# Ordering of the softmax-denominator accumulator across attention units in the fused attention and FFN kernel

A Trainium2 kernel in raw Bass for eight cores, reviewed for correctness before it was run.

## The reference

~~~python
import numpy as np
import jax
import jax.numpy as jnp
def _softmax(x, axis=-1):
    return jax.nn.softmax(x, axis=axis)
def _gelu(x):
    return jax.nn.gelu(x, approximate=True)
def _silu(x):
    return jax.nn.silu(x)
def _sigmoid(x):
    return jax.nn.sigmoid(x)
def _layernorm(x, axis=-1, eps=1e-5):
    m = jnp.mean(x, axis=axis, keepdims=True)
    v = jnp.var(x, axis=axis, keepdims=True)
    return (x - m) / jnp.sqrt(v + eps)
def _scatter_add(tgt, idx, src, axis=0):
    return tgt.at[idx].add(src)
def _segment_sum(src, seg, n):
    return jax.ops.segment_sum(src, seg, n)
kernel_name = 'mk_prb_d1_jaxref_1024_b75b6d'
def setup_inputs(seed: int = 0):
    np.random.seed(seed)
    _w = jnp.asarray
    def _L0_attn_setup():
        import jax, jax.numpy as jnp
        import numpy as np
        import math
        E = 1024
        H = 16
        D = 32
        DEPTH = 12
        LAMBDA_INIT = 0.8 - 0.6 * math.exp(-0.3 * DEPTH)
        B, T = (4, 1024)
        EPS = 1e-05
        key = jax.random.key(seed)
        ks = jax.random.split(key, 10)
        s = 0.02
        return {'x': jax.random.normal(ks[0], (B, T, E), jnp.float32), 'Wq': jax.random.normal(ks[1], (E, E), jnp.float32) * s, 'Wk': jax.random.normal(ks[2], (E, E), jnp.float32) * s, 'Wv': jax.random.normal(ks[3], (E, E), jnp.float32) * s, 'Wo': jax.random.normal(ks[4], (E, E), jnp.float32) * s, 'lambda_q1': jax.random.normal(ks[5], (D,), jnp.float32) * 0.1, 'lambda_k1': jax.random.normal(ks[6], (D,), jnp.float32) * 0.1, 'lambda_q2': jax.random.normal(ks[7], (D,), jnp.float32) * 0.1, 'lambda_k2': jax.random.normal(ks[8], (D,), jnp.float32) * 0.1, 'g': jnp.ones((2 * D,), jnp.float32)}
    _L0_attn_in = _L0_attn_setup()
    def _L0_ffn_setup():
        import jax, jax.numpy as jnp
        import numpy as np
        D_IN, D_HID = (1024, 4096)
        def _ternary(key, shape):
            return jax.random.randint(key, shape, -1, 2).astype(jnp.float32)
        def _tlin(x, w, s):
            return jnp.einsum('bsi,oi->bso', x, w) * s
        key = jax.random.key(seed)
        ks = jax.random.split(key, 12)
        inv = lambda fan: 1.0 / np.sqrt(fan).astype(np.float32)
        return {'x': jax.random.normal(ks[0], (4, 2048, D_IN), dtype=jnp.float32), 'w1_w': _ternary(ks[1], (D_HID, D_IN)), 'w1_s': jax.random.uniform(ks[2], (D_HID,), dtype=jnp.float32) * inv(D_IN), 'w2_w': _ternary(ks[3], (D_HID, D_IN)), 'w2_s': jax.random.uniform(ks[4], (D_HID,), dtype=jnp.float32) * inv(D_IN), 'h1_w': _ternary(ks[5], (D_HID, D_HID)), 'h1_s': jax.random.uniform(ks[6], (D_HID,), dtype=jnp.float32) * inv(D_HID), 'h2_w': _ternary(ks[7], (D_HID, D_HID)), 'h2_s': jax.random.uniform(ks[8], (D_HID,), dtype=jnp.float32) * inv(D_HID), 'w3_w': _ternary(ks[9], (D_IN, D_HID)), 'w3_s': jax.random.uniform(ks[10], (D_IN,), dtype=jnp.float32) * inv(D_HID)}
    _L0_ffn_in = _L0_ffn_setup()
    _d = {
        "L0_attn_x": _L0_attn_in["x"],
        "L0_attn_Wq": _L0_attn_in["Wq"],
        "L0_attn_Wk": _L0_attn_in["Wk"],
        "L0_attn_Wv": _L0_attn_in["Wv"],
        "L0_attn_Wo": _L0_attn_in["Wo"],
        "L0_attn_lambda_q1": _L0_attn_in["lambda_q1"],
        "L0_attn_lambda_k1": _L0_attn_in["lambda_k1"],
        "L0_attn_lambda_q2": _L0_attn_in["lambda_q2"],
        "L0_attn_lambda_k2": _L0_attn_in["lambda_k2"],
        "L0_attn_g": _L0_attn_in["g"],
        "L0_ffn_w1_w": _L0_ffn_in["w1_w"],
        "L0_ffn_w1_s": _L0_ffn_in["w1_s"],
        "L0_ffn_w2_w": _L0_ffn_in["w2_w"],
        "L0_ffn_w2_s": _L0_ffn_in["w2_s"],
        "L0_ffn_h1_w": _L0_ffn_in["h1_w"],
        "L0_ffn_h1_s": _L0_ffn_in["h1_s"],
        "L0_ffn_h2_w": _L0_ffn_in["h2_w"],
        "L0_ffn_h2_s": _L0_ffn_in["h2_s"],
        "L0_ffn_w3_w": _L0_ffn_in["w3_w"],
        "L0_ffn_w3_s": _L0_ffn_in["w3_s"],
    }
    _x0 = _d["L0_attn_x"]
    _d["L0_attn_x"] = jax.random.normal(jax.random.fold_in(jax.random.key(seed), 1), (4, 4096, 1024), dtype=_x0.dtype)
    del _x0
    return _d
def reference(L0_attn_x, L0_attn_Wq, L0_attn_Wk, L0_attn_Wv, L0_attn_Wo, L0_attn_lambda_q1, L0_attn_lambda_k1, L0_attn_lambda_q2, L0_attn_lambda_k2, L0_attn_g, L0_ffn_w1_w, L0_ffn_w1_s, L0_ffn_w2_w, L0_ffn_w2_s, L0_ffn_h1_w, L0_ffn_h1_s, L0_ffn_h2_w, L0_ffn_h2_s, L0_ffn_w3_w, L0_ffn_w3_s):
    def _L0_attn_ref(x, Wq, Wk, Wv, Wo, lambda_q1, lambda_k1, lambda_q2, lambda_k2, g):
        import jax, jax.numpy as jnp
        import numpy as np
        import math
        E = 1024
        H = 16
        D = 32
        DEPTH = 12
        LAMBDA_INIT = 0.8 - 0.6 * math.exp(-0.3 * DEPTH)
        B, T = (4, 1024)
        EPS = 1e-05
        b, t, _ = x.shape
        scaling = D ** (-0.5)
        q = (x @ Wq.T).reshape(b, t, 2 * H, D).transpose(0, 2, 1, 3) * scaling
        k = (x @ Wk.T).reshape(b, t, 2 * H, D).transpose(0, 2, 1, 3)
        v = (x @ Wv.T).reshape(b, t, H, 2 * D).transpose(0, 2, 1, 3)
        aw = jnp.einsum('bhqd,bhkd->bhqk', q, k)
        aw = jnp.nan_to_num(aw)
        aw = jax.nn.softmax(aw.astype(jnp.float32), axis=-1).astype(q.dtype)
        lam1 = jnp.exp(jnp.sum(lambda_q1 * lambda_k1))
        lam2 = jnp.exp(jnp.sum(lambda_q2 * lambda_k2))
        lam = lam1 - lam2 + LAMBDA_INIT
        aw = aw.reshape(b, H, 2, t, t)
        aw = aw[:, :, 0] - lam * aw[:, :, 1]
        attn = jnp.einsum('bhqk,bhkd->bhqd', aw, v)
        attn = attn * jax.lax.rsqrt(jnp.mean(attn * attn, axis=-1, keepdims=True) + EPS) * g
        attn = attn * (1.0 - LAMBDA_INIT)
        attn = attn.transpose(0, 2, 1, 3).reshape(b, t, H * 2 * D)
        return attn @ Wo.T
    def _L0_ffn_ref(x, w1_w, w1_s, w2_w, w2_s, h1_w, h1_s, h2_w, h2_s, w3_w, w3_s):
        import jax, jax.numpy as jnp
        import numpy as np
        D_IN, D_HID = (1024, 4096)
        def _ternary(key, shape):
            return jax.random.randint(key, shape, -1, 2).astype(jnp.float32)
        def _tlin(x, w, s):
            return jnp.einsum('bsi,oi->bso', x, w) * s
        h = jax.nn.silu(_tlin(x, w1_w, w1_s)) * _tlin(x, w2_w, w2_s)
        h = jax.nn.gelu(_tlin(h, h1_w, h1_s), approximate=False)
        h = jax.nn.gelu(_tlin(h, h2_w, h2_s), approximate=False)
        return _tlin(h, w3_w, w3_s)
    x = L0_attn_x
    xn = _layernorm(x, axis=-1)
    x = x + _L0_attn_ref(xn, L0_attn_Wq, L0_attn_Wk, L0_attn_Wv, L0_attn_Wo, L0_attn_lambda_q1, L0_attn_lambda_k1, L0_attn_lambda_q2, L0_attn_lambda_k2, L0_attn_g) + _L0_ffn_ref(xn, L0_ffn_w1_w, L0_ffn_w1_s, L0_ffn_w2_w, L0_ffn_w2_s, L0_ffn_h1_w, L0_ffn_h1_s, L0_ffn_h2_w, L0_ffn_h2_s, L0_ffn_w3_w, L0_ffn_w3_s)
    return x
~~~

## The kernel before

This version failed with a data race:

~~~text
RaceCondition: Single-core race (core 0)
WRITE(acc) without proper synchronization with prior op READ(acc) which is DVE instruction #878, but this WRITE is only synchronized with DVE instructions through #877.
Prior Instruction I-31774 : DVE TensorTensor out=[dt.bfloat16@accb_set:[[2048, 128], [1, 2048]]] in=[dt.float32@acc_set:[[2048, 128], [1, 2048]], dt.bfloat16@e1_set:[[2048, 128], [1, 2048]]] op=AluOpType.add  update:S[s_dve]++1
Current Instruction I-31778 : DVE TensorTensor out=[dt.float32@acc_set:[[2048, 128], [1, 2048]]] in=[dt.bfloat16@e2_set:[[2048, 128], [1, 2048]], dt.bfloat16@e0_set:[[2048, 128], [1, 2048]]] op=AluOpType.add  update:S[s_dve]++1
~~~

~~~python
import math
import contextlib
import numpy as np
import concourse.bass as bass
import concourse.mybir as mybir
from concourse.bass_utils import run_bass_kernel_spmd
F32 = mybir.dt.float32
BF16 = mybir.dt.bfloat16
AF = mybir.ActivationFunctionType
OP = mybir.AluOpType
AX = mybir.AxisListType.X
SEQ, OWN, DM = 4096, 2048, 1024
NG = 8
NQC = 4
NKT = 32
QT = 512
LAMBDA_INIT = 0.8 - 0.6 * math.exp(-0.3 * 12)
ONE_M_LI = 1.0 - LAMBDA_INIT
QK_SCALE = 32.0 ** -0.25
EPS = 1e-5
Z_SHIFT = 40
TAIL_FILL = 110
GELU_BATCH = 4
GELU_BOOST = 12
class Sem:
    __slots__ = ("h", "n")
    def __init__(self, h):
        self.h = h
        self.n = 0
class Lane:
    def __init__(self, name, sem):
        self.name = name
        self.sem = sem
        self.q = []
        self.passed = {}
    def _waits(self, after):
        out = []
        for tok in after:
            if tok is None:
                continue
            s, v = tok
            if v <= 0 or self.passed.get(id(s), 0) >= v:
                continue
            self.passed[id(s)] = v
            out.append((s, v))
        return out
    def op(self, fn, after=(), mark=True):
        waits = self._waits(after)
        if mark:
            self.sem.n += 1
        self.q.append((waits, fn, (self.sem, 1) if mark else None))
        return (self.sem, self.sem.n) if mark else None
    def dma(self, fn, sem, after=()):
        waits = self._waits(after)
        sem.n += 16
        self.q.append((waits, fn, (sem, 16)))
        return (sem, sem.n)
    def hold(self, after):
        waits = self._waits(after)
        if waits:
            self.q.append((waits, None, None))
    def body(self):
        def run(eng):
            for waits, fn, inc in self.q:
                for s, v in waits:
                    eng.wait_ge(s.h, v)
                if fn is None:
                    continue
                ins = fn(eng)
                if inc is not None:
                    ins.then_inc(inc[0].h, inc[1])
        return run
class Ring:
    def __init__(self, aps, sems=None):
        self.aps = aps
        self.sems = sems
        self.free = [() for _ in aps]
        self.i = -1
    def take(self):
        self.i = (self.i + 1) % len(self.aps)
        return self.i, self.aps[self.i], self.free[self.i]
def build():
    nc = bass.Bass("TRN2", target_bir_lowering=False)
    D = nc.dram_tensor
    x_d = D("x", [SEQ, DM], F32, kind="ExternalInput").ap()
    wq_d = D("wqm", [128, 8192], F32, kind="ExternalInput").ap()
    wk_d = D("wkm", [2, 128, 4096], F32, kind="ExternalInput").ap()
    wv_d = D("wvm", [2, 128, 4096], F32, kind="ExternalInput").ap()
    wo_d = D("wom", [2, 128, 4096], F32, kind="ExternalInput").ap()
    w12_d = D("w12m", [16, 128, 4096], F32, kind="ExternalInput").ap()
    h1_d = D("h1m", [32, 128, 4096], F32, kind="ExternalInput").ap()
    h2_d = D("h2m", [32, 128, 4096], F32, kind="ExternalInput").ap()
    w3_d = D("w3m", [8, 128, 4096], F32, kind="ExternalInput").ap()
    sc_d = D("scales", [128, 128], F32, kind="ExternalInput").ap()
    w3s_d = D("w3sb", [128, 1024], F32, kind="ExternalInput").ap()
    g_d = D("g128", [128, 1], F32, kind="ExternalInput").ap()
    lv_d = D("lamvec", [128, 128], F32, kind="ExternalInput").ap()
    out_d = D("out", [OWN, DM], F32, kind="ExternalOutput").ap()
    k_s = D("k_scr", [8, 128, 4096], BF16, kind="Internal").ap()
    v_s = D("v_scr", [8, 128, 4096], BF16, kind="Internal").ap()
    q_s = D("q_scr", [8, 128, 2048], BF16, kind="Internal").ap()
    a_s = D("a_scr", [3, 128, 16384], BF16, kind="Internal").ap()
    f_s = D("f_scr", [OWN, DM], F32, kind="Internal").ap()
    stack = contextlib.ExitStack()
    def sem(n):
        return Sem(stack.enter_context(nc.semaphore(n)))
    def sems(n, k):
        return [sem(f"{n}{i}") for i in range(k)]
    pe = Lane("tensor", sem("s_pe"))
    act = Lane("scalar", sem("s_act"))
    dve = Lane("vector", sem("s_dve"))
    pool = Lane("gpsimd", sem("s_pool"))
    sp = Lane("sync", sem("s_sp"))
    def A(n, s, d):
        return nc.alloc_sbuf_tensor(n, s, d).ap()
    identb = A("identb", [128, 128], BF16)
    band = A("band", [128, 160], BF16)
    halves = A("halves", [128, 128], BF16)
    ones64 = A("ones64", [128, 64], BF16)
    ones16 = A("ones16", [16, 128], F32)
    ident16 = A("ident16", [16, 16], F32)
    diag16 = A("diag16", [16, 16], F32)
    epsb = A("epsb", [128, 1], F32)
    zshb = A("zshb", [128, 1], F32)
    scl = A("scl", [128, 128], F32)
    s1s, s2s, h1s, h2s = (scl[:, 32 * i:32 * (i + 1)] for i in range(4))
    g128 = A("g128s", [128, 1], F32)
    g128s = A("g128sc", [128, 1], F32)
    lvs = A("lvs", [128, 128], F32)
    lmt = A("lmt", [128, 72], F32)
    lamb = A("lamb", [128, 1], F32)
    biasb = A("biasb", [128, 16], F32)
    kmx = A("kmx", [16, 8], F32)
    qmx = A("qmx", [16, 4], F32)
    mx2 = A("mx2", [16, 4], F32)
    kbuf = [A(f"kb{i}", [128, 2048], BF16) for i in range(2)]
    vbuf = [A(f"vb{i}", [128, 2048], BF16) for i in range(2)]
    qbuf = [A(f"qb{i}", [128, 512], BF16) for i in range(2)]
    wbuf = [A(f"wb{i}", [128, 4096], BF16) for i in range(5)]
    bufX = A("bufX", [128, 16384], BF16)
    wring = Ring(wbuf, sems("s_w", 5))
    def fetch_w(src):
        i, ap, free = wring.take()
        tok = pool.dma(lambda e, d=ap, s=src: e.dma_start(d, s), wring.sems[i], free)
        wring.free[i] = ()
        return i, ap, tok
    def drop_w(i, tok):
        wring.free[i] = (tok,)
    s_c = sems("s_c", 4)
    chain = [None]
    def fill(fn):
        chain[0] = pool.op(fn, [chain[0]])
        return chain[0]
    fill(lambda e: e.memset(identb, 0.0))
    t_id = fill(lambda e: e.affine_select(
        out=identb, in_=identb, compare_op=OP.not_equal, fill=1.0, base=0,
        pattern=[[-1, 128]], channel_multiplier=1))
    t_epsb = fill(lambda e: e.memset(epsb, EPS))
    wv = [fetch_w(wv_d[0]), fetch_w(wv_d[1])]
    wk = [fetch_w(wk_d[0]), fetch_w(wk_d[1])]
    s_wq = sem("s_wq")
    t_wq = pool.dma(lambda e: e.dma_start(bufX[:, 0:8192], wq_d), s_wq)
    fill(lambda e: e.memset(band, 0.0))
    fill(lambda e: e.memset(band[0:64, 32:33], 1.0))
    t_band = fill(lambda e: e.memset(band[64:128, 33:34], 1.0))
    fill(lambda e: e.memset(halves, 0.0))
    fill(lambda e: e.memset(halves[0:64, 0:64], 1.0))
    fill(lambda e: e.memset(halves[64:128, 64:128], 1.0))
    fill(lambda e: e.memset(ones64, 1.0))
    fill(lambda e: e.memset(ones16, 1.0))
    fill(lambda e: e.memset(zshb, Z_SHIFT * math.log(2.0)))
    fill(lambda e: e.memset(ident16, 0.0))
    t_const = fill(lambda e: e.affine_select(
        out=ident16, in_=ident16, compare_op=OP.not_equal, fill=1.0, base=0,
        pattern=[[-1, 16]], channel_multiplier=1))
    t_scl = pool.dma(lambda e: e.dma_start(scl, sc_d), s_c[0])
    t_g = pool.dma(lambda e: e.dma_start(g128, g_d), s_c[1])
    t_lv = pool.dma(lambda e: e.dma_start(lvs, lv_d), s_c[2])
    top = contextlib.ExitStack()
    xn_own = top.enter_context(nc.sbuf_tensor("xn_own", [128, 16384], BF16)).ap()
    ph1 = contextlib.ExitStack()
    def S1(n, s, d):
        return ph1.enter_context(nc.sbuf_tensor(n, s, d)).ap()
    xoth = [S1(f"xoth{i}", [128, 4096], BF16) for i in range(2)]
    xt = Ring([S1(f"xt{i}", [128, 1024], F32) for i in range(4)], sems("s_xt", 4))
    xnb = Ring([S1(f"xnb{i}", [128, 1024], BF16) for i in range(3)])
    stg = Ring([S1(f"stg{i}", [128, 4096], BF16) for i in range(3)], sems("s_stg", 3))
    sqb = Ring([S1(f"sqb{i}", [128, 512], BF16) for i in range(4)])
    lnst = Ring([S1(f"lnst{i}", [128, 18], F32) for i in range(4)])
    pstat = [ph1.enter_context(nc.psum_tensor(f"pstat{i}", [128, 512], F32)).ap()
             for i in range(2)]
    ptr = Ring([ph1.enter_context(nc.psum_tensor(f"ptr{i}", [128, 512], F32)).ap().bitcast(BF16)
                for i in range(2)])
    ppj = Ring([ph1.enter_context(nc.psum_tensor(f"ppj{i}", [128, 512], F32)).ap()
                for i in range(4)])
    def own_blk(b):
        return xn_own[:, 4096 * b:4096 * (b + 1)]
    blk_tok = [[None] * 4 for _ in range(8)]
    oth_free = [(), ()]
    tiles = {}
    def ln_a(j):
        i, xap, free = xt.take()
        t_x = sp.dma(lambda e: e.dma_start(xap, x_d[128 * j:128 * (j + 1), :]), xt.sems[i], free)
        _, st, stfree = lnst.take()
        t0 = dve.op(lambda e: e.bn_stats(st[:, 0:6], xap[:, 0:512]), [t_x, *stfree])
        t1 = dve.op(lambda e: e.bn_stats(st[:, 6:12], xap[:, 512:1024]))
        t2 = dve.op(lambda e: e.bn_aggr(st[:, 12:14], st[:, 0:12]), [t1])
        t3 = act.op(lambda e: e.activation(st[:, 14:15], st[:, 13:14], AF.Ln, bias=epsb,
                                           scale=1.0), [t2, t_epsb])
        t4 = act.op(lambda e: e.activation(st[:, 15:16], st[:, 14:15], AF.Exp, scale=-0.5), [t3])
        tiles[j] = (i, xap, lnst.i, st, t4)
    def ln_b(j):
        i, xap, si, st, t_rs = tiles.pop(j)
        b, tt = divmod(j, 4)
        _, nb, nfree = xnb.take()
        t_n = dve.op(lambda e: e.tensor_scalar(nb, xap, st[:, 12:13], st[:, 15:16],
                                               OP.subtract, OP.mult), [t_rs, *nfree])
        xt.free[i] = (t_n,)
        lnst.free[si] = (t_n,)
        pi, pt, pfree = ptr.take()
        for c in range(8):
            t_t = pe.op(lambda e, c=c: e.transpose(pt[:, 128 * c:128 * (c + 1)],
                                                   nb[:, 128 * c:128 * (c + 1)], identb),
                        [t_n, t_id, *pfree] if c == 0 else (), mark=(c == 7))
        xnb.free[xnb.i] = (t_t,)
        dst = own_blk(b) if b < 4 else xoth[b % 2]
        wfree = oth_free[b % 2] if b >= 4 else ()
        t_e = act.op(lambda e: e.activation(
            dst.rearrange("p (c t) -> p c t", c=8)[:, :, 128 * tt:128 * (tt + 1)],
            pt.rearrange("p (c t) -> p c t", c=8), AF.Copy), [t_t, *wfree])
        ptr.free[pi] = (t_e,)
        blk_tok[b][tt] = t_e
    def ln_steps():
        for j in range(32):
            if j == 0:
                ln_a(0)
            if j + 1 < 32:
                ln_a(j + 1)
            ln_b(j)
            yield
    lns = ln_steps()
    stores = []
    stat_free = [(), ()]
    w_last = {}
    def proj_block(b):
        blk = (own_blk(b) if b < 4 else xoth[b % 2]).rearrange("p (c t) -> p c t", c=8)
        groups = []
        v_groups = [("v", tt, dh) for tt in range(4) for dh in range(2)]
        k_groups = [("k", g, 0) for g in range(8)]
        q_groups = [("q", g, 0) for g in range(8)] if b < 4 else []
        groups = v_groups + k_groups + q_groups if b == 0 else k_groups + q_groups + v_groups
        every = len(groups) // 4
        st_tiles = {}
        late = []
        def stage(kind):
            if kind not in st_tiles:
                i, ap, free = stg.take()
                st_tiles[kind] = (i, ap, free)
            return st_tiles[kind]
        def emit_stat(kind, g, sq_i, t_sq):
            p = pstat[0] if kind == "k" else pstat[1]
            sf = stat_free[0 if kind == "k" else 1]
            t = pe.op(lambda e: e.matmul(p, band[:, 32 - 2 * g:160 - 2 * g], sqb.aps[sq_i],
                                         start=(g == 0), stop=(g == 7)),
                      [t_sq, t_band, *(sf if g == 0 else ())])
            sqb.free[sq_i] = (t,)
            if g == 7:
                dst = kmx[:, b:b + 1] if kind == "k" else qmx[:, b:b + 1]
                t_r = dve.op(lambda e: e.reduce_max(dst, p[0:16, :], axis=AX), [t])
                stat_free[0 if kind == "k" else 1] = (t_r,)
                w_last["mx"] = t_r
        for n, (kind, a, dh) in enumerate(groups):
            pi, pp, pfree = ppj.take()
            toks = blk_tok[b] if kind != "v" else [blk_tok[b][a]]
            wt = {"k": [wk[0][2], wk[1][2]], "v": [wv[0][2], wv[1][2]], "q": [t_wq]}[kind]
            for ic in range(8):
                if kind == "v":
                    lhs = blk[:, ic, 128 * a:128 * (a + 1)]
                    o = 1024 * (ic % 4) + 512 * dh
                    rhs = wv[ic // 4][1][:, o:o + 512]
                else:
                    o = 1024 * (ic % 4) + 128 * a
                    lhs = (wk[ic // 4][1][:, o:o + 128] if kind == "k"
                           else bufX[:, 1024 * ic + 128 * a:1024 * ic + 128 * (a + 1)])
                    rhs = blk[:, ic, :]
                t_mm = pe.op(lambda e, lhs=lhs, rhs=rhs, ic=ic, pp=pp: e.matmul(
                    pp, lhs, rhs, start=(ic == 0), stop=(ic == 7)),
                    [*toks, *wt, *pfree] if ic == 0 else (), mark=(ic == 7))
            w_last[kind] = t_mm
            si, sap, sfree = stage(kind)
            if kind == "v":
                dst = sap.rearrange("p (g t d) -> p g t d", g=8, t=4)[:, 4 * dh:4 * dh + 4, a, :]
                t_e = dve.op(lambda e, dst=dst, pp=pp: e.tensor_copy(
                    dst, pp.rearrange("p (g d) -> p g d", g=4)), [t_mm, *sfree])
                ppj.free[pi] = (t_e,)
            else:
                dst = sap[:, 512 * a:512 * (a + 1)]
                t_e = act.op(lambda e, dst=dst, pp=pp: e.activation(dst, pp, AF.Copy,
                                                                    scale=QK_SCALE),
                             [t_mm, *sfree])
                ppj.free[pi] = (t_e,)
                _, sq, sqfree = sqb.take()
                t_sq = dve.op(lambda e, sq=sq, dst=dst: e.tensor_mul(sq, dst, dst),
                              [t_e, *sqfree])
                late.append((kind, a, sqb.i, t_sq))
            last_of = {"k": 7, "q": 7}.get(kind)
            if (kind == "v" and a == 3 and dh == 1) or a == last_of:
                if kind == "v":
                    t_s = sp.dma(lambda e, sap=sap: e.dma_start(
                        v_s[:, :, 512 * b:512 * (b + 1)].rearrange("g p t -> p g t"),
                        sap.rearrange("p (g t) -> p g t", g=8)), stg.sems[si], [t_e])
                else:
                    dd = k_s if kind == "k" else q_s
                    t_s = sp.dma(lambda e, sap=sap, dd=dd: e.dma_start(
                        dd[:, :, 512 * b:512 * (b + 1)].rearrange("g p t -> p g t"),
                        sap.rearrange("p (g t) -> p g t", g=8)), stg.sems[si], [t_e])
                stg.free[si] = (t_s,)
                stores.append(t_s)
            if len(late) > 2:
                emit_stat(*late.pop(0))
            if n % every == every - 1:
                next(lns, None)
        for x in late:
            emit_stat(*x)
        if b >= 4:
            oth_free[b % 2] = (w_last["k"], w_last["v"])
    for _ in range(4):
        next(lns)
    for b in range(8):
        proj_block(b)
    for kind, ws in (("v", wv), ("k", wk)):
        for w in ws:
            drop_w(w[0], w_last[kind])
    t = dve.op(lambda e: e.reduce_max(mx2[:, 0:1], kmx, axis=AX), [w_last["mx"]])
    t = dve.op(lambda e: e.reduce_max(mx2[:, 1:2], qmx, axis=AX))
    t = dve.op(lambda e: e.tensor_add(mx2[:, 2:3], mx2[:, 0:1], mx2[:, 1:2]), [t])
    t = dve.op(lambda e: e.tensor_single_scalar(mx2[:, 3:4], mx2[:, 2:3], -0.5, OP.mult), [t])
    t = dve.op(lambda e: e.tensor_scalar(diag16, ident16, mx2[:, 3:4], None, OP.mult),
               [t, t_const])
    pb = pstat[0][:, 0:16]
    t = pe.op(lambda e: e.matmul(pb, ones16, diag16, start=True, stop=True),
              [t, *stat_free[0]])
    t_bias = dve.op(lambda e: e.tensor_copy(biasb, pb), [t])
    t = dve.op(lambda e: e.tensor_mul(lmt[:, 0:32], lvs[:, 0:32], lvs[:, 32:64]), [t_lv])
    t2 = dve.op(lambda e: e.tensor_mul(lmt[:, 32:64], lvs[:, 64:96], lvs[:, 96:128]))
    t = dve.op(lambda e: e.reduce_sum(lmt[:, 64:65], lmt[:, 0:32], axis=AX), [t2])
    t = dve.op(lambda e: e.reduce_sum(lmt[:, 65:66], lmt[:, 32:64], axis=AX))
    t = act.op(lambda e: e.activation(lmt[:, 66:68], lmt[:, 64:66], AF.Exp), [t])
    t = dve.op(lambda e: e.tensor_sub(lmt[:, 68:69], lmt[:, 66:67], lmt[:, 67:68]), [t])
    t_lam = dve.op(lambda e: e.tensor_single_scalar(lamb, lmt[:, 68:69], LAMBDA_INIT, OP.add),
                   [t])
    t_gs = act.op(lambda e: e.activation(g128s, g128, AF.Copy, scale=ONE_M_LI), [t_g])
    ppj_last = [x for f in ppj.free for x in f]
    ptr_last = [x for f in ptr.free for x in f]
    ph1.close()
    ph2 = contextlib.ExitStack()
    t0b = [ph2.enter_context(nc.sbuf_tensor(f"t0b{i}", [128, 1024], F32)).ap() for i in range(2)]
    astg = Ring([ph2.enter_context(nc.sbuf_tensor(f"astg{i}", [128, 1536], BF16)).ap()
                 for i in range(3)], sems("s_as", 3))
    pM = [ph2.enter_context(nc.psum_tensor(f"pM{i}", [128, 1024], F32)).ap() for i in range(4)]
    pM_free = [(t_bias, *stat_free[1]), tuple(ptr_last), tuple(ppj_last), tuple(ppj_last)]
    t0_free = [tuple(stores), tuple(stores)]
    a_tok = [None] * 32
    a_stores = []
    s_k, s_v, s_q = sems("s_k", 2), sems("s_v", 2), sems("s_q", 2)
    units = [(qc, g) for qc in range(NQC) for g in range(NG)]
    k_free, v_free, q_free = [(), ()], [(), ()], [(), ()]
    k_tok, v_tok, q_tok = {}, {}, {}
    def load_k(n):
        u, hf = divmod(n, 2)
        if u >= len(units):
            return
        g = units[u][1]
        k_tok[n] = sp.dma(lambda e: e.dma_start(kbuf[n % 2], k_s[g][:, 2048 * hf:2048 * (hf + 1)]),
                          s_k[n % 2], [*stores, *k_free[n % 2]])
    def load_v(n):
        u, hf = divmod(n, 2)
        if u >= len(units):
            return
        g = units[u][1]
        v_tok[n] = sp.dma(lambda e: e.dma_start(vbuf[n % 2], v_s[g][:, 2048 * hf:2048 * (hf + 1)]),
                          s_v[n % 2], [*stores, *v_free[n % 2]])
    def load_q(u):
        if u >= len(units):
            return
        qc, g = units[u]
        q_tok[u] = sp.dma(lambda e: e.dma_start(qbuf[u % 2], q_s[g][:, QT * qc:QT * (qc + 1)]),
                          s_q[u % 2], [*stores, *q_free[u % 2]])
    load_q(0)
    load_k(0)
    load_v(0)
    load_k(1)
    load_v(1)
    load_q(1)
    w12 = None
    for ot in range(32):
        if ot % 2 == 0:
            w12 = fetch_w(w12_d[ot // 2])
        wo_ = 2048 * (ot % 2)
        wap, t_w = w12[1], w12[2]
        ai, ast, afree = astg.take()
        for hf in range(2):
            pu, pw = pM[2 * hf], pM[2 * hf + 1]
            for which, pp in ((0, pu), (1, pw)):
                for ic in range(8):
                    lhs = wap[:, wo_ + 1024 * which + 128 * ic:wo_ + 1024 * which + 128 * (ic + 1)]
                    for cc in range(2):
                        rhs = xn_own[:, 4096 * (2 * hf + cc) + 512 * ic:
                                     4096 * (2 * hf + cc) + 512 * (ic + 1)]
                        first = ic == 0 and cc == 0
                        last = ic == 7 and cc == 1
                        tk = pe.op(lambda e, pp=pp, lhs=lhs, rhs=rhs, ic=ic, cc=cc: e.matmul(
                            pp[:, 512 * cc:512 * (cc + 1)], lhs, rhs,
                            start=(ic == 0), stop=(ic == 7)),
                            [t_w, *pM_free[2 * hf + which]] if first else (), mark=last)
                if which == 0:
                    t_u = tk
            t_si = act.op(lambda e, pu=pu, hf=hf, ot=ot: e.activation(
                t0b[hf], pu, AF.Silu, scale=s1s[:, ot:ot + 1]), [t_u, t_scl, *t0_free[hf]])
            pM_free[2 * hf] = (t_si,)
            if hf == 0:
                dve.op(lambda e, pw=pw, ot=ot: e.scalar_tensor_tensor(
                    bufX[:, 512 * ot:512 * (ot + 1)], pw[:, 0:512], s2s[:, ot:ot + 1],
                    t0b[0][:, 0:512], OP.mult, OP.mult), [t_si, tk, t_scl, w_last["q"]])
                t_v = dve.op(lambda e, pw=pw, ot=ot, ast=ast: e.scalar_tensor_tensor(
                    ast[:, 0:512], pw[:, 512:1024], s2s[:, ot:ot + 1],
                    t0b[0][:, 512:1024], OP.mult, OP.mult), afree)
                a_tok[ot] = t_v
            else:
                t_v = dve.op(lambda e, pw=pw, ot=ot, ast=ast: e.scalar_tensor_tensor(
                    ast[:, 512:1536], pw, s2s[:, ot:ot + 1],
                    t0b[1], OP.mult, OP.mult), [t_si, tk])
            t0_free[hf] = (t_v,)
            pM_free[2 * hf + 1] = (t_v,)
        if ot % 2 == 1:
            drop_w(w12[0], tk)
        t_as = sp.dma(lambda e, ast=ast, ot=ot: e.dma_start(
            a_s[:, :, 512 * ot:512 * (ot + 1)].rearrange("c p t -> p c t"),
            ast.rearrange("p (c t) -> p c t", c=3)), astg.sems[ai], [t_v])
        astg.free[ai] = (t_as,)
        a_stores.append(t_as)
    t_w12 = tk
    ph2.close()
    top.close()
    ph3 = contextlib.ExitStack()
    def S3(n, s, d):
        return ph3.enter_context(nc.sbuf_tensor(n, s, d)).ap()
    bufY = S3("bufY", [128, 16384], BF16)
    cat = S3("cat", [128, NG * QT], BF16)
    gst = Ring([S3(f"gst{i}", [128, GELU_BATCH * 512], F32) for i in range(2)])
    eb = [S3(f"e{i}", [128, 2048], BF16) for i in range(3)]
    acc = S3("acc", [128, 2048], F32)
    accb = S3("accb", [128, 2048], BF16)
    sA = S3("sA", [128, 512], F32)
    sB = S3("sB", [128, 512], F32)
    rA = S3("rA", [128, 512], F32)
    rB = S3("rB", [128, 512], F32)
    csq = S3("csq", [128, 512], BF16)
    w3sb = S3("w3bc", [128, 1024], F32)
    xo = Ring([S3(f"xo{i}", [128, 512], F32) for i in range(2)], sems("s_xo", 2))
    ft = Ring([S3(f"ft{i}", [128, 512], F32) for i in range(2)], sems("s_ft", 2))
    s_x = sem("s_bx")
    psS = ph3.enter_context(nc.psum_tensor("psS", [128, 2048], F32)).ap()
    psA = ph3.enter_context(nc.psum_tensor("psA", [128, 512], F32)).ap()
    psB = ph3.enter_context(nc.psum_tensor("psB", [128, 512], F32)).ap()
    psF = [ph3.enter_context(nc.psum_tensor(f"psF{i}", [128, 512], F32)).ap() for i in range(2)]
    p2_done = [t_w12, *pM_free[0], *pM_free[1], *pM_free[2], *pM_free[3], *a_stores]
    act.hold(p2_done)
    dve.hold(p2_done)
    sp.hold(p2_done)
    t_w3s = sp.dma(lambda e: e.dma_start(w3sb, w3s_d), s_c[3])
    f_free = [tuple(pM_free[3]), tuple(pM_free[3])]
    fstate = {"cur": 1, "n": 0, "len": 0}
    def f_take(length):
        fstate["cur"] ^= 1
        fstate["n"] = 0
        fstate["len"] = length
        return fstate["cur"]
    cat_tok = {}
    wo_due = []
    boost = [0]
    f_store = {}
    def h_stage(src_d, src, dst, ssc, src_tok):
        dst_tok = [None] * 32
        held = []
        for ot in range(32):
            wi, wap, t_w = fetch_w(src_d[ot])
            b = f_take(32)
            pf = psF[b]
            for ic in range(32):
                tk = pe.op(lambda e, pf=pf, wap=wap, ic=ic: e.matmul(
                    pf, wap[:, 128 * ic:128 * (ic + 1)], src[:, 512 * ic:512 * (ic + 1)],
                    start=(ic == 0), stop=(ic == 31)),
                    [src_tok[ic], *((t_w, *f_free[b]) if ic == 0 else ())], mark=(ic == 31))
                fstate["n"] += 1
                if ic < 31:
                    yield
            drop_w(wi, tk)
            if ot % GELU_BATCH == 0:
                gi, gap, gfree = gst.take()
            o = 512 * (ot % GELU_BATCH)
            t_e = dve.op(lambda e, gap=gap, o=o, pf=pf, ot=ot: e.tensor_scalar(
                gap[:, o:o + 512], pf, ssc[:, ot:ot + 1], None, OP.mult), [tk, *gfree])
            f_free[b] = (t_e,)
            if ot % GELU_BATCH == GELU_BATCH - 1:
                o0 = 512 * (ot + 1 - GELU_BATCH)
                t_g_ = act.op(lambda e, gap=gap, o0=o0: e.activation(
                    dst[:, o0:o0 + 512 * GELU_BATCH], gap, AF.Gelu), [t_e])
                gst.free[gi] = (t_g_,)
                for k in range(GELU_BATCH):
                    dst_tok[ot - k] = t_g_
                boost[0] = GELU_BOOST
            yield
            if ot % 4 == 3:
                yield from wo_maybe()
        last_pe[0] = tk
        return dst_tok
    last_pe = [None]
    def w3_stage(c, src, src_tok):
        for dh in range(2):
            ws = [fetch_w(w3_d[4 * dh + s]) for s in range(4)]
            for tt in range(4):
                r0 = 512 * c + 128 * tt
                xi, xap, xfree = xo.take()
                t_x = sp.dma(lambda e, xap=xap, r0=r0, dh=dh: e.dma_start(
                    xap, x_d[r0:r0 + 128, 512 * dh:512 * (dh + 1)]), xo.sems[xi], xfree)
                b = f_take(32)
                pf = psF[b]
                for ic in range(32):
                    wsl = ws[ic // 8]
                    lastw = ic % 8 == 7 and (tt == 3 or ic == 31)
                    tk = pe.op(lambda e, pf=pf, wsl=wsl, ic=ic, tt=tt: e.matmul(
                        pf, src[:, 512 * ic + 128 * tt:512 * ic + 128 * (tt + 1)],
                        wsl[1][:, 512 * (ic % 8):512 * (ic % 8 + 1)],
                        start=(ic == 0), stop=(ic == 31)),
                        [src_tok[ic], wsl[2], *(f_free[b] if ic == 0 else ())], mark=lastw)
                    if lastw and tt == 3:
                        drop_w(wsl[0], tk)
                    fstate["n"] += 1
                    if ic < 31:
                        yield
                ti, tap, tfree = ft.take()
                t_a = dve.op(lambda e, tap=tap, pf=pf, dh=dh: e.tensor_mul(
                    tap, pf, w3sb[:, 512 * dh:512 * (dh + 1)]), [tk, t_w3s, *tfree])
                f_free[b] = (t_a,)
                t_b = dve.op(lambda e, tap=tap, xap=xap: e.tensor_add(tap, tap, xap), [t_a, t_x])
                xo.free[xi] = (t_b,)
                t_s = sp.dma(lambda e, tap=tap, r0=r0, dh=dh: e.dma_start(
                    f_s[r0:r0 + 128, 512 * dh:512 * (dh + 1)], tap), ft.sems[ti], [t_b])
                ft.free[ti] = (t_s,)
                f_store[(c, tt, dh)] = t_s
                yield
                yield from wo_maybe()
        last_pe[0] = tk
    out_toks = []
    def wo_stage(c):
        for dh in range(2):
            wi, wap, t_w = fetch_w(wo_d[dh])
            for tt in range(4):
                r0 = 512 * c + 128 * tt
                xi, xap, xfree = xo.take()
                t_x = sp.dma(lambda e, xap=xap, r0=r0, dh=dh: e.dma_start(
                    xap, f_s[r0:r0 + 128, 512 * dh:512 * (dh + 1)]), xo.sems[xi],
                    [*xfree, f_store[(c, tt, dh)]])
                b = f_take(8)
                pf = psF[b]
                for g in range(NG):
                    tk = pe.op(lambda e, pf=pf, wap=wap, g=g, tt=tt: e.matmul(
                        pf, cat[:, QT * g + 128 * tt:QT * g + 128 * (tt + 1)],
                        wap[:, 512 * g:512 * (g + 1)], start=(g == 0), stop=(g == 7)),
                        [cat_tok[(c, g)], *((t_w, *f_free[b]) if g == 0 else ())],
                        mark=(g == 7))
                    fstate["n"] += 1
                    if g < 7:
                        yield
                ti, tap, tfree = ft.take()
                t_o = dve.op(lambda e, tap=tap, pf=pf, xap=xap: e.tensor_add(tap, pf, xap),
                             [tk, t_x, *tfree])
                f_free[b] = (t_o,)
                xo.free[xi] = (t_o,)
                t_s = sp.dma(lambda e, tap=tap, r0=r0, dh=dh: e.dma_start(
                    out_d[r0:r0 + 128, 512 * dh:512 * (dh + 1)], tap), ft.sems[ti], [t_o])
                ft.free[ti] = (t_s,)
                out_toks.append(t_s)
                yield
            drop_w(wi, tk)
        cat_free[0] = tk
    cat_free = [None]
    def wo_maybe():
        while wo_due and (wo_due[0], 3, 1) in f_store:
            yield from wo_stage(wo_due.pop(0))
    def ffn():
        a, b = bufX, bufY
        a1_tok = a_tok
        for c in range(NQC):
            a2_tok = yield from h_stage(h1_d, a, b, h1s, a1_tok)
            a3_tok = yield from h_stage(h2_d, b, a, h2s, a2_tok)
            if c + 1 < NQC:
                t_ld = sp.dma(lambda e, b=b, c=c: e.dma_start(b, a_s[c]), s_x, [last_pe[0]])
                a1_tok = [t_ld] * 32
            yield from w3_stage(c, a, a3_tok)
            a, b = b, a
        yield from wo_maybe()
    filler = ffn()
    def pump(n):
        for k in range(n):
            if next(filler, "end") == "end":
                return k
        return n
    steps = [(u, kt) for u in range(len(units)) for kt in range(NKT)]
    e_free = [(), (), ()]
    s_tok, x_tok, add_tok = {}, {}, {}
    av_free = [tuple(pM_free[2])]
    acc_prev = [None]
    accb_free = [()]
    def emit_s(i):
        u, kt = steps[i]
        n = 2 * u + kt // 16
        kb, qb = kbuf[n % 2], qbuf[u % 2]
        o = 128 * (kt % 16)
        after = [k_tok[n], q_tok[u]]
        after += [x_tok[i - 1]] if i else [*pM_free[0], *pM_free[1]]
        for h in range(4):
            tk = pe.op(lambda e, h=h: e.matmul(
                psS[:, 512 * h:512 * (h + 1)], kb[32 * h:32 * (h + 1), o:o + 128],
                qb[32 * h:32 * (h + 1), :], start=True, stop=True,
                tile_position=(32 * h, 0)), after if h == 0 else (), mark=(h == 3))
        s_tok[i] = tk
        if kt % 16 == 15:
            k_free[n % 2] = (tk,)
            load_k(n + 2)
        if kt == 31:
            q_free[u % 2] = (tk,)
            load_q(u + 2)
    def emit_exp(i):
        u, kt = steps[i]
        g = units[u][1]
        ee = eb[i % 3]
        for p in range(2):
            tk = act.op(lambda e, p=p: e.activation(
                ee[:, 1024 * p:1024 * (p + 1)], psS[:, 1024 * p:1024 * (p + 1)], AF.Exp,
                bias=biasb[:, 2 * g + p:2 * g + p + 1]),
                [s_tok[i], t_bias, *e_free[i % 3]] if p == 0 else ())
        x_tok[i] = tk
    def emit_av(i):
        u, kt = steps[i]
        n = 2 * u + kt // 16
        vb = vbuf[n % 2]
        o = 128 * (kt % 16)
        ee = eb[i % 3]
        after = [x_tok[i], v_tok[n], *(av_free[0] if kt == 0 else ())]
        for j, (dst, h, lo) in enumerate(((psA, 0, 0), (psA, 2, 64), (psB, 1, 0), (psB, 3, 64))):
            tk = pe.op(lambda e, dst=dst, h=h, lo=lo: e.matmul(
                dst[lo:lo + 64, :], vb[:, o + lo:o + lo + 64], ee[:, 512 * h:512 * (h + 1)],
                start=(kt == 0), stop=(kt == 31), tile_position=(0, lo)),
                after if j == 0 else (), mark=(j == 3))
        if kt % 16 == 15:
            v_free[n % 2] = (tk,)
            load_v(n + 2)
        return tk
    def emit_add(i):
        kt = steps[i][1]
        ee = eb[i % 3]
        if kt == 0:
            return None
        if kt == 1:
            tk = dve.op(lambda e: e.tensor_add(acc, eb[(i - 1) % 3], ee), [x_tok[i]])
            add_tok[i - 1] = tk
        elif kt == NKT - 1:
            tk = dve.op(lambda e: e.tensor_add(accb, acc, ee),
                        [x_tok[i], acc_prev[0], *accb_free[0]])
        else:
            tk = dve.op(lambda e: e.tensor_add(acc, acc, ee), [x_tok[i], acc_prev[0]])
        acc_prev[0] = tk
        add_tok[i] = tk
        return tk
    pending = []
    def aux_bank():
        return fstate["cur"] ^ 1
    def finish(u, t_av, t_acc, t_evA, t_evB):
        qc, g = units[u]
        st = {}
        def z(which):
            b = aux_bank()
            pf = psF[b]
            for j, (h, lo) in enumerate(((which, 0), (2 + which, 64))):
                tk = pe.op(lambda e, h=h, lo=lo: e.matmul(
                    pf[lo:lo + 64, :], ones64, accb[:, 512 * h:512 * (h + 1)],
                    start=True, stop=True, tile_position=(0, lo)),
                    [t_acc, t_const, *f_free[b]] if j == 0 else (), mark=(j == 1))
            r = rA if which == 0 else rB
            t1 = act.op(lambda e: e.activation(r, pf, AF.Ln, scale=2.0 ** Z_SHIFT),
                        [tk, st.get("free")])
            f_free[b] = (t1,)
            t2 = act.op(lambda e: e.activation(r, r, AF.Exp, bias=zshb, scale=-1.0), [t1])
            if which == 0:
                st["n0"] = dve.op(lambda e: e.tensor_mul(sA, sA, rA), [t2, t_evA])
            else:
                accb_free[0] = (tk,)
                t3 = dve.op(lambda e: e.scalar_tensor_tensor(
                    sB, sB, lamb, rB, OP.mult, OP.mult), [t2, t_evB, t_lam])
                t4 = dve.op(lambda e: e.tensor_sub(sA, sA, sB), [t3, st["n0"]])
                st["sq"] = act.op(lambda e: e.activation(csq, sA, AF.Square), [t4])
        def ms():
            b = aux_bank()
            pf = psF[b]
            tk = pe.op(lambda e: e.matmul(pf, halves, csq, start=True, stop=True),
                       [st["sq"], *f_free[b]])
            t1 = act.op(lambda e: e.activation(rA, pf, AF.Ln, bias=epsb, scale=1.0 / 64), [tk])
            f_free[b] = (t1,)
            t2 = act.op(lambda e: e.activation(rB, rA, AF.Exp, scale=-0.5), [t1])
            cat_tok[(qc, g)] = dve.op(lambda e: e.scalar_tensor_tensor(
                cat[:, QT * g:QT * (g + 1)], sA, g128s, rB, OP.mult, OP.mult),
                [t2, t_gs, cat_free[0]])
            if g == NG - 1:
                wo_due.append(qc)
        pending.extend([lambda: z(0), lambda: z(1), ms])
    n_fill = NQC * (1024 + 1024 + 256) + (NQC - 1) * 64
    rate = (n_fill - TAIL_FILL) / len(steps)
    done = 0.0
    emitted = 0
    emit_s(0)
    emit_exp(0)
    for i, (u, kt) in enumerate(steps):
        if i + 1 < len(steps):
            if i >= 2:
                e_free[(i + 1) % 3] = (av_done, add_tok.get(i - 2))
            emit_s(i + 1)
        t_av = emit_av(i)
        av_done = t_av
        if i + 1 < len(steps):
            emit_exp(i + 1)
        if kt == NKT - 1:
            t_evA = dve.op(lambda e: e.tensor_copy(sA, psA), [t_av])
            t_evB = dve.op(lambda e: e.tensor_copy(sB, psB), [t_av])
            av_free[0] = (t_evB,)
        t_add = emit_add(i)
        if kt == NKT - 1:
            finish(u, t_av, t_add, t_evA, t_evB)
        done += rate
        want = int(done) - emitted
        if boost[0] and want > 0:
            want = want + boost[0]
            boost[0] = 0
        elif want > 0:
            want = max(0, want - 1) if emitted > done - 40 else want
        quota = want
        while quota > 0:
            if pending and fstate["len"] == 32 and 8 <= fstate["n"] <= 26:
                pending.pop(0)()
                pending_gap = min(quota, 6)
                got = pump(pending_gap)
            else:
                got = pump(1)
            quota -= max(got, 1)
            emitted += got
    while pending:
        if fstate["n"] < fstate["len"] - 1:
            pending.pop(0)()
        pump(16)
    while pump(1):
        pass
    sp.hold(out_toks)
    with nc.Block() as block:
        block.sync(sp.body())
        block.tensor(pe.body())
        block.scalar(act.body())
        block.vector(dve.body())
        block.gpsimd(pool.body())
    ph3.close()
    stack.close()
    return nc
def host_layout(inputs):
    def W(a):
        return np.ascontiguousarray(np.asarray(a), dtype=np.float32)
    def f(n):
        return np.asarray(inputs["L0_" + n])
    o = {}
    o["wqm"] = W(f("attn_Wq").T.reshape(8, 128, 1024).transpose(1, 0, 2).reshape(128, 8192))
    for n in ("k", "v"):
        o[f"w{n}m"] = W(f("attn_W" + n).T.reshape(2, 4, 128, 1024).transpose(0, 2, 1, 3)
                        .reshape(2, 128, 4096))
    o["wom"] = W(f("attn_Wo").T.reshape(8, 128, 2, 512).transpose(2, 1, 0, 3)
                 .reshape(2, 128, 4096))
    w1 = f("ffn_w1_w").reshape(32, 128, 8, 128).transpose(0, 3, 2, 1).reshape(32, 128, 1024)
    w2 = f("ffn_w2_w").reshape(32, 128, 8, 128).transpose(0, 3, 2, 1).reshape(32, 128, 1024)
    o["w12m"] = W(np.concatenate([w1, w2], axis=2).reshape(16, 2, 128, 2048)
                  .transpose(0, 2, 1, 3).reshape(16, 128, 4096))
    o["h1m"] = W(f("ffn_h1_w").reshape(32, 128, 32, 128).transpose(0, 3, 2, 1)
                 .reshape(32, 128, 4096))
    o["h2m"] = W(f("ffn_h2_w").reshape(32, 128, 32, 128).transpose(0, 3, 2, 1)
                 .reshape(32, 128, 4096))
    o["w3m"] = W(f("ffn_w3_w").T.reshape(4, 8, 128, 2, 512).transpose(3, 0, 2, 1, 4)
                 .reshape(8, 128, 4096))
    o["scales"] = W(np.concatenate([f("ffn_" + n).reshape(32, 128).T
                                    for n in ("w1_s", "w2_s", "h1_s", "h2_s")], axis=1))
    o["w3sb"] = W(np.tile(f("ffn_w3_s").reshape(1, 1024), (128, 1)))
    g = f("attn_g")
    o["g128"] = W(np.concatenate([g, g]).reshape(128, 1))
    o["lamvec"] = W(np.tile(np.concatenate([f("attn_lambda_q1"), f("attn_lambda_k1"),
                                            f("attn_lambda_q2"), f("attn_lambda_k2")])
                            .reshape(1, 128), (128, 1)))
    return o
def kernel(**inputs):
    shared = host_layout(inputs)
    x = np.ascontiguousarray(np.asarray(inputs["L0_attn_x"]), dtype=np.float32)
    nc = build()
    in_maps = []
    for c in range(8):
        b, h = c // 2, c % 2
        xb = x[b]
        xc = np.ascontiguousarray(np.concatenate(
            [xb[h * OWN:(h + 1) * OWN], xb[(1 - h) * OWN:(2 - h) * OWN]]))
        m = dict(shared)
        m["x"] = xc
        in_maps.append(m)
    res = run_bass_kernel_spmd(nc, in_maps, core_ids=list(range(8)))
    out = np.empty((4, SEQ, DM), dtype=np.float32)
    for c in range(8):
        b, h = c // 2, c % 2
        out[b, h * OWN:(h + 1) * OWN] = res.results[c]["out"]
    return out
~~~

## The change

The kernel computes layer norm, differential attention and a five-matrix ternary FFN on eight cores, pumping FFN matmuls into the gaps of the attention loop. Each attention unit sums its 32 exp tiles into `acc` on the Vector engine, and the last sum goes to `accb` for the denominator matmuls. The change makes the first add of a unit, which overwrites `acc`, wait for the last add of the previous unit, which reads it. It does so with the token already kept in `acc_prev[0]`.

~~~diff
--- before.py
+++ after.py
@@ -663,9 +663,10 @@
         ee = eb[i % 3]
         if kt == 0:
             return None
         if kt == 1:
-            tk = dve.op(lambda e: e.tensor_add(acc, eb[(i - 1) % 3], ee), [x_tok[i]])
+            tk = dve.op(lambda e: e.tensor_add(acc, eb[(i - 1) % 3], ee),
+                        [x_tok[i], acc_prev[0]])
             add_tok[i - 1] = tk
         elif kt == NKT - 1:
             tk = dve.op(lambda e: e.tensor_add(accb, acc, ee),
                         [x_tok[i], acc_prev[0], *accb_free[0]])
~~~

## The check

The check is the build for the chip, then a run in the instruction-level simulator with its race detector on. The run must end, and the outputs must be finite and agree with the reference within bounds. The ways it can end:

A. it passes
B. a data race: two accesses to the same memory (SBUF, PSUM or DRAM) that nothing orders, a PSUM bank conflict among them
C. a semaphore race: a wait that different increments can meet, or an increment or clear that is not ordered with a wait and can change what the wait sees
D. deadlock or hang: instructions wait on each other for ever, whether the build finds the cycle, the simulator stops, or the run times out
E. NaN or inf turns up in an output or on the way
F. wrong values: finite, but they differ from the reference by more than the check allows
G. a read of memory that was never written or still holds another tile's data, or an access out of bounds
H. the build refuses the kernel: no space, an operand or instruction that the hardware rules do not allow, or a check of the builder such as low-precision accumulation
I. the chip stops the program with an error

## The review, before the run

**The changed wait.** At `kt == NKT - 1` the add reads `acc`, writes `accb`, and falls through to `acc_prev[0] = tk`. At `kt == 1` of the next unit the write of `acc` now waits `[x_tok[i], acc_prev[0]]`, exactly the missing edge. In unit 0 the token is None and `_waits` skips it. The token belongs to an earlier op of the same lane, so it cannot block. The Trainium skill's VectorE page says same-engine order alone does not make dependent accesses safe, so a real semaphore wait is the right remedy.

**Why it surfaced late.** About 408 Vector ops precede phase 3, and each unit adds roughly 46. Instruction #878 therefore falls near the end of unit 10. Earlier units were covered when `z(0)`, which waits `t_acc`, happened to be emitted before the next unit's `kt == 1` add. Other phase-dependent gaps deserve the most suspicion.

**Finish buffers.**
- `accb`: the rewrite waits `accb_free[0]`, the PE token of `z(1)`; `z(0)` is earlier on PE. Safe.
- `sA`, `sB`: `t_evA` waits only `t_av`, but the chained adds have synchronised Vector past the previous `cat` write, emitted some 25 steps earlier. That write itself waited on Square and PE through `t2`.
- `rA`, `rB`: the ACT writes in `z` follow PE, which waited `t_acc`; that covers the previous unit's Vector readers and, through `cat`, its ACT Exp.
- `csq`: ACT already waited for the previous `ms` matmul.

**exp tiles.** `e_free[(i + 1) % 3] = (av_done, add_tok.get(i - 2))` names the last users of that buffer. For kt 0 the token is set by the kt 1 add, one step before it is needed.

**PSUM.** psS, psA, psB and two psF use all eight banks. `psS` waits `x_tok[i - 1]`; `psA` and `psB` wait `t_evB`, which follows `t_evA`. Aux work takes `cur ^ 1`, waits `f_free[b]` and replaces it, so the next `f_take` sees it.

**`cat`, the least trusted place.** It has one buffer, and `cat_free[0]` helps only if `wo_stage(c)` is emitted before the next query chunk overwrites slot 0.
- The rate is (9408−110)/1024 ≈ 9.08 fillers per step.
- c=0: w3 ends at 2304; `wo_stage` runs at 2432–2496, steps 268–275. The overwrite comes after step 287.
- c=1: at worst it ends at 4864, step 536, before 543.
- c=2: `ms` of unit 23 lands near step 771, before w3 ends at 7040 (step 775), so the output projection follows at once and ends near 783, before 799.
- Tail: about 98–111 fillers remain, and draining `pending` takes at most four pumps of 16. `wo_due` therefore holds 3 before w3 ends.

**FFN buffers.** Gelu writes follow `t_e`, which follows PE reads of the old contents. The `a_s` reload waits `last_pe[0]`. w3 holds four of five weight slots, and `wo_stage` starts inside w3 only after its last tile dropped them.

**Semaphores and deadlock.** Each DMA ring slot and each K, V and Q buffer has its own semaphore, and a consumer waits for it before reuse. Every token names an op emitted earlier, so the waits form no cycle.

**Values.** K/Q groups and V heads match the `psA`/`psB` pairing. Half the sum of the squared-norm maxima bounds the scores. The 2^40 shift cancels through `zshb`. Own-first token order leaves softmax unchanged. The residual stays fp32; bf16 error in attention and FFN is small beside it.

**Build and uninitialised reads.** Shapes and operands are unchanged, and the earlier run reached past h1, h2, w3 and one output projection. The later buffer swap uses the same code.

Chances: A 88%, B 5%, C 1%, D 2%, E 0.5%, F 2.5%, G 0.5%, H 0.3%, I 0.2%.

Forecast: A

## The result

The version passed the check. It also gave the right result on a Trainium2 chip.

## Why

The earlier run and this one differ in a single wait, so together they decide the main point.

**`acc` across units.** The add at `kt == NKT - 1` reads `acc` and writes `accb`. The add at `kt == 1` of the next unit overwrites `acc`. Before, that write waited only for `[x_tok[i]]`, and the detector reported it as ordered through DVE #877, one short of the reader #878.

- The place can be counted out. 408 Vector ops precede the attention loop. At the last add of unit index 9 there are 330 adds and evacuations and 36 finish ops, which leaves 104 FFN and output-projection ops. That fits roughly 2,900 filler steps.
- The buffers agree. Step 319 uses `eb[319 % 3]`, which is `e1`, and step 321 adds `e2` and `e0`, as printed.
- The new wait `[x_tok[i], acc_prev[0]]` names exactly that reader, because `acc_prev[0] = tk` is reached from all three branches. Had that line sat only in the last branch, the token would have been the `kt == 30` add, and this wait would not have covered the read of `acc`.

**`accb`.** Both `z` matmul pairs read it, and the next unit's last add waits `*accb_free[0]`, set when `z(1)` is emitted. This needs `pending` to be drained before the next `kt == 31`. A new tile opens about every 3.5 steps, so it is. A drain slower than a unit would have left an old token there.

**exp tiles.** `e_free[(i + 1) % 3] = (av_done, add_tok.get(i - 2))` names the PE and Vector users of that buffer. The first tile of a unit is summed one step later, and `add_tok[i - 1] = tk` records it in time. Without that line `.get` would return None and the wait would vanish silently.

**PSUM.** `psS` has one copy, guarded by `after += [x_tok[i - 1]]`. `psA` and `psB` are guarded by `av_free[0] = (t_evB,)`, and `t_evB` follows `t_evA` on the same semaphore. `aux_bank()` names the bank that the current FFN group is not using, and `z` and `ms`, which call it, both wait for and replace `f_free[b]`.

**`cat`.** Its order is partly fixed by emission: `cat_free[0]` is read when `ms` is emitted, so `wo_stage(c)` must already have been emitted. At about 9.08 fillers per step the projections of chunks 0, 1 and 2 end no later than about steps 275, 536 and 783. The overwrites come after steps 287, 543 and 799. A much lower rate would let new attention rows replace ones not yet projected.

**Numbers.** The factor `2.0 ** Z_SHIFT` inside Ln is cancelled by the bias `zshb` in the following Exp, so the result is 1/Z. The check's comparison confirms this for the inputs used.

**Not settled.** No run removes any of the other waits, so their necessity is read from the code. The earlier run stopped at its first race, so the passing run alone speaks for everything after unit index 9. Which earlier wait had covered #877 is not shown. Whether the old version would have given wrong numbers on the chip was not run.

## On a chip

A simulator pass leaves real engine and DMA timing open, and the Trainium skill's VectorE page measures stale same-engine reads after writes when no semaphore stands between them; this fault was a write after a read, which that page does not measure. Here the chip also gave the right result, which rests on the stated result and closes the question for that run, not for speed or every timing.

## The review in hindsight

The forecast was right. The deciding step was following the token: the `kt == NKT - 1` add "falls through to `acc_prev[0] = tk`", so the new wait names the very reader in the error. Working out the `cat` emission times then closed the place where a wait alone would not have been enough.

One point is loose, without effect. "Instruction #878 therefore falls near the end of unit 10" took an average of 46 ops per unit. It holds for the tenth unit, which is index 9, but elsewhere the same review counts from unit 0, and read as an index it is one too high. Unit index 10 ends at step 351, whose tile is `eb[0]`, but the message shows `e1`. Step 319, the end of unit index 9, gives `e1` and then `e2` with `e0`. Matching the printed buffer names modulo 3 leaves one unit in three, which together with the estimate would have fixed the index.

The remark that same-engine order does not make "dependent accesses" safe is also wider than the skill's measurement, which covers reads after writes.

## What to carry to other kernels

When an accumulator's last step writes to a different buffer, that step still reads the accumulator, so the next round's first overwrite needs a wait that covers it, same engine or not. Check that the stored token is updated in every branch, the last one included. Where a token is looked up while the program is being emitted, count out that the op it should name has already been emitted.
